# A change to a kernel

A Trainium2 kernel in raw Bass. Each change is traced through the code before it is run; then its result is given, and at the end why.

## The inputs

From the reference program:

~~~python
kernel_name = 'mk_adaln_d2_jaxref_r8_ef5b47'
~~~

The reference program's inputs, by name, type and shape:

~~~text
L0_attn_x: float32 [4, 512, 128]
L0_attn_W_q: float32 [128, 128]
L0_attn_W_dkv: float32 [128, 32]
L0_attn_W_uk: float32 [32, 128]
L0_attn_W_uv: float32 [32, 128]
L0_attn_W_o: float32 [128, 128]
L0_attn_ln_gamma: float32 [32]
L0_attn_ln_beta: float32 [32]
L0_ffn_Wr: float32 [128, 8]
L0_ffn_br: float32 [8]
L0_ffn_W1: float32 [8, 128, 256]
L0_ffn_b1: float32 [8, 256]
L0_ffn_W2: float32 [8, 256, 128]
L0_ffn_b2: float32 [8, 128]
L0_c: float32 [4, 128]
L0_wmod: float32 [128, 768]
L1_attn_w_attn: float32 [384, 128]
L1_attn_b_attn: float32 [384]
L1_attn_la_attn: float32 [32, 128]
L1_attn_lb_attn: float32 [384, 32]
L1_attn_w_proj: float32 [128, 128]
L1_attn_b_proj: float32 [128]
L1_attn_la_proj: float32 [32, 128]
L1_attn_lb_proj: float32 [128, 32]
L1_ffn_Wr: float32 [128, 8]
L1_ffn_W1: float32 [8, 128, 512]
L1_ffn_b1: float32 [8, 512]
L1_ffn_W2: float32 [8, 512, 128]
L1_ffn_b2: float32 [8, 128]
L1_c: float32 [4, 128]
L1_wmod: float32 [128, 768]
~~~

## The kernel

This version passes the check below. Parts that the changes do not touch are left out, as marked.

~~~python
from contextlib import ExitStack
import numpy as np
import concourse.bass as bass
from concourse import mybir
ALU = mybir.AluOpType
ACT = mybir.ActivationFunctionType
AX = mybir.AxisListType.X
F32 = mybir.dt.float32
BF16 = mybir.dt.bfloat16
U32 = mybir.dt.uint32
LAYERS = 2
B, T, C = 4, 512, 128
# ... lines 13 to 15 left out
NH, HD = 16, 8
GH = 4
NG = NH // GH
STEPS = B * NG
# ... lines 20 to 39 left out
def build(nc, a, out):
    with ExitStack() as ctx:
        def sb(name, shape, dt=F32):
            return ctx.enter_context(nc.sbuf_tensor(name, shape, dt))
        def sem(name):
            return ctx.enter_context(nc.semaphore(name))
# ... lines 46 to 48 left out
        hT = sb("hT", [P, B * T])
# ... lines 50 to 53 left out
        before = sb("before", [P, P], BF16)
# ... lines 55 to 60 left out
        cT = sb("cT", [P, LAYERS * B])
        silu = sb("silu", [P, 3, LAYERS * B])
        modT = sb("modT", [P, LAYERS, 6, B])
        gates = sb("gates", [P, LAYERS * B, 2, C])
# ... lines 65 to 69 left out
        wqkv = sb("wqkv", [P, 3 * C])
# ... lines 71 to 74 left out
        bqk = sb("bqk", [P, 2])
        bv = sb("bv", [P, C])
        bproj = sb("bproj", [1, C])
        wo = sb("wo", [P, LAYERS, C])
        wr = sb("wr", [P, LAYERS, NE])
# ... lines 80 to 82 left out
        b1 = [sb(f"b1_{L}", [P, NE, FC[L]]) for L in range(LAYERS)]
# ... lines 84 to 96 left out
        parts = sb("parts", [P, 2, 3, T], BF16)
# ... lines 98 to 106 left out
        rot = sb("rot", [P, 2, T])
        full = sb("full", [P, 2, T])
        gT = sb("gT", [NE, T])
        pw = sb("pw", [P, P_SLOTS, T])
        wmod = pw[:, 0:3, :].rearrange("p a (b n) -> p (a b n)", b=1).rearrange("p (l n) -> p l n", l=LAYERS)
# ... lines 112 to 150 left out
        scr_m = nc.dram_tensor("scr_m", (B, NG, 48, P), BF16, kind="Internal").ap()
        ld_x = [sem(f"ld_x{b}") for b in range(B)]
        ld_small, ld_mod, ld_attn, ld_moe = sem("ld_small"), sem("ld_mod"), sem("ld_attn"), sem("ld_moe")
        ld_latent = sem("ld_latent")
        ld_exp = [sem(f"ld_exp{k}") for k in range(W_SLOTS)]
        tails, pool_init = sem("tails"), sem("pool_init")
        act_silu, dve_silu, setup = sem("act_silu"), sem("dve_silu"), sem("setup")
        swapped, factors, updated = sem("swapped"), sem("factors"), sem("updated")
        pair_full = sem("pair_full")
        bank_full = sem("bank_full")
        ln_stat, ln_mv, ln_ve, ln_rstd = sem("ln_stat"), sem("ln_mv"), sem("ln_ve"), sem("ln_rstd")
        lat_stat, lat_mv, lat_ve, lat_rstd = sem("lat_stat"), sem("lat_mv"), sem("lat_ve"), sem("lat_rstd")
        lat_copied = sem("lat_copied")
        ln_xn, h_ready, latn_ready, latT_ready = sem("ln_xn"), sem("h_ready"), sem("latn_ready"), sem("latT_ready")
        rotated, biased, split, v_ready = sem("rotated"), sem("biased"), sem("split"), sem("v_ready")
        scr_done = [[sem(f"scr_{n}{b}") for b in range(B)] for n in "qk"]
        op_loaded = [[sem(f"op_loaded{i}_{g}") for g in range(NG)] for i in range(2)]
        reduced, msplit, m_copied = sem("reduced"), sem("msplit"), sem("m_copied")
        m_out, m_in = [sem(f"m_out{g}") for g in range(NG)], [sem(f"m_in{g}") for g in range(NG)]
        weights, pv_done, pv_copied = sem("weights"), sem("pv_done"), sem("pv_copied")
        o_step, oT_ready, gated, x_done = sem("o_step"), sem("oT_ready"), sem("gated"), sem("x_done")
        logits_read, route_step, exp_in, exp_out = sem("logits_read"), sem("route_step"), sem("exp_in"), sem("exp_out")
        gate_ready, gT_ready, acc_step, hidden0 = sem("gate_ready"), sem("gT_ready"), sem("acc_step"), sem("hidden0")
        acc_started = sem("acc_started")
        chosen, pos_ready, gsplit, xsplit = sem("chosen"), sem("pos_ready"), sem("gsplit"), sem("xsplit")
        slots_ready, slotsT_ready = sem("slots_ready"), sem("slotsT_ready")
        buf_ready, slot_w_ready = sem("buf_ready"), sem("slot_w_ready")
        hidden1, yT_ready, y_turned, y_split = sem("hidden1"), sem("yT_ready"), sem("y_turned"), sem("y_split")
        summed, stored = sem("summed"), sem("stored")
# ... lines 180 to 184 left out
        n_mod = 16 * (2 + LAYERS)
        n_small = 16 * (len(SMALL) - 2)
        wq_in = a["L0_attn_W_q"]
        attn_loads = [
            (wq[:, 0, :], wq_in), (wuk[:, 0, :], a["L0_attn_W_uk"]), (wuv[:], a["L0_attn_W_uv"]),
            (wdkv[:], a["L0_attn_W_dkv"]), (lnlat[:], a["lnlat"]), (wqkv[:], a["w_attnT"]),
            (la_attn[:], a["L1_attn_la_attn"]), (lb_attn[:], a["lb_attnT"]), (la_proj[:], a["L1_attn_la_proj"]),
            (lb_proj[:], a["lb_projT"]), (bqk[:], a["bqk"]), (bv[:], a["bv"]), (bproj[:], a["bproj"]),
# ... lines 193 to 204 left out
        def _(sp):
            xv = a["L0_attn_x"].rearrange("b (i p) c -> b p i c", p=P)
            for n in SMALL[:2]:
                sp.dma_start(smalls[n][:], a[n]).then_inc(ld_mod, 16)
            for L in range(LAYERS):
                sp.dma_start(wmod[:, L, :], a[f"L{L}_wmod"]).then_inc(ld_mod, 16)
            for b in range(B):
                sp.dma_start(x[:, b * NI:(b + 1) * NI, :], xv[b]).then_inc(ld_x[b], 16)
            for dst, src in attn_loads[:5]:
                sp.dma_start(dst, src).then_inc(ld_latent, 16)
            for n in SMALL[2:]:
                sp.dma_start(smalls[n][:], a[n]).then_inc(ld_small, 16)
            for dst, src in attn_loads[5:]:
                sp.dma_start(dst, src).then_inc(ld_attn, 16)
            sp.wait_ge(ld_small, n_small)
            for b in range(B):
                for tile_, scr in ((tail_q, scr_q), (tail_k, scr_k)):
                    for h0 in (0, NH // 2):
                        sp.dma_start(scr[b, h0:h0 + NH // 2, MAX_ROW:HALF, :], tile_[:]).then_inc(tails, 16)
            sp.dma_start(w1_0, a["L0_ffn_W1"].rearrange("e p n -> p e n")).then_inc(ld_moe, 16)
            for e in range(NE):
                sp.dma_start(w2_0[:, e], a["L0_ffn_W2"][e].rearrange("(k p) n -> p k n", p=P)).then_inc(ld_moe, 16)
            def load_expert(e):
                k = e % W_SLOTS
                if e >= W_SLOTS:
                    sp.wait_ge(y_split, 5 * (e - W_SLOTS + 1))
                sp.dma_start(w1_1[:, k, :], a["L1_ffn_W1"][e]).then_inc(ld_exp[k], 16)
                sp.dma_start(w2_1[:, k], a["L1_ffn_W2"][e].rearrange("(k p) n -> p k n", p=P))\
                  .then_inc(ld_exp[k], 16)
            def write_parts(L, b):
                for n, (scr, order_) in enumerate(((scr_q, Q_PARTS), (scr_k, K_PARTS))):
                    sp.wait_ge(split, 8 * (L * B + b) + 4 * (n + 1))
                    for r, part in enumerate(order_):
                        sp.dma_start(scr[b, :, r * HD:(r + 1) * HD, :], parts[:, n, part, :])\
                          .then_inc(scr_done[n][b], 16)
            def load_operands(L, b):
                sp.wait_ge(scr_done[0][b], 96 * (L + 1))
                sp.wait_ge(scr_done[1][b], 96 * (L + 1))
                for g in range(NG):
                    gs = L * STEPS + b * NG + g
                    if gs >= 2 * NG:
                        sp.wait_ge(pv_done, gs - 2 * NG + 1)
                    for par in range(2):
                        heads = slice(g * GH + par, (g + 1) * GH, 2)
                        rows = slice(par * HALF, (par + 1) * HALF)
                        sp.dma_start(qop[rows, b % 2, 2 * g:2 * g + 2, :],
                                     scr_q[b, heads].rearrange("h r t -> r h t")).then_inc(op_loaded[b % 2][g], 16)
                        sp.dma_start(kop[rows, b % 2, heads, :],
                                     scr_k[b, heads].rearrange("h r t -> r h t")).then_inc(op_loaded[b % 2][g], 16)
            for L in range(LAYERS):
                write_parts(L, 0)
                if L == 0:
                    sp.wait_ge(tails, 16 * 4 * B)
                    sp.wait_ge(pool_init, 4)
# ... lines 259 to 262 left out
                if L == 1:
                    sp.wait_ge(acc_step, B * NE * NI)
# ... lines 265 to 272 left out
            for b in range(B):
                sp.wait_ge(x_done, (2 * LAYERS - 1) * B + b + 1)
                sp.dma_start(ov[b], x[:, b * NI:(b + 1) * NI, :]).then_inc(stored, 16)
            sp.wait_ge(stored, 16 * B)
        @block.gpsimd
        def _(pool):
# ... lines 279 to 284 left out
            def stat(L, half, b):
                n = (2 * L + half) * B + b
                pool.wait_ge(ln_mv, NI * (n + 1))
                nc.gpsimd.tensor_scalar(ve[:, b, :], mv[:, b, :, 1], EPS, None, ALU.add).then_inc(ln_ve, 1)
                pool.wait_ge(ln_ve, n + 1)
                nc.gpsimd.tensor_tensor(rstd[:, b, :], ve[:, b, :], negh[:], ALU.pow).then_inc(ln_rstd, 1)
            def lat(b):
                pool.wait_ge(lat_mv, NI * (b + 1))
                nc.gpsimd.tensor_scalar(lve[:], lmv[:, :, 1], EPS, None, ALU.add).then_inc(lat_ve, 1)
                pool.wait_ge(lat_ve, b + 1)
                nc.gpsimd.tensor_tensor(lrstd[:], lve[:], negh[:], ALU.pow).then_inc(lat_rstd, 1)
            def max_turn(L, s):
                b, g = divmod(s, NG)
                gs = L * STEPS + s
# ... lines 299 to 301 left out
                src = scr_m[b, g].rearrange("(r part k) q -> r part k q", r=2, part=3)
                for par in range(2):
                    row = par * HALF + MAX_ROW
                    pool.dma_start(qop[row:row + 3, b % 2, 2 * g:2 * g + 2, :].rearrange("p j (i q) -> p (j i) q", i=NI),
                                   src[par]).then_inc(m_in[g], 16)
            work = dict(stat=stat, lat=lat, max_turn=max_turn)
# ... lines 308 to 311 left out
        def _(act):
            nb = [0]
            def next_bank():
                nb[0] += 1
                act.wait_ge(bank_full, nb[0])
                return bank[(nb[0] - 1) % 3]
            def modulation():
                act.wait_ge(ld_mod, n_mod)
                nc.scalar.activation(silu[:, 0, :], cT[:], ACT.Exp, scale=-1.0).then_inc(act_silu, 1)
            def turn(L, half, b):
                src = next_bank()
                act.wait_ge(setup, 2)
                nc.scalar.activation(hT[:, b * T:(b + 1) * T], src[:], ACT.Identity,
                                     scale=modT[:, L, 3 * half + 1, b:b + 1],
                                     bias=modT[:, L, 3 * half, b:b + 1]).then_inc(h_ready, 1)
            def lat_turn(b):
                src = next_bank()
# ... lines 329 to 334 stand in the diff
                if u == 0 and gs >= 2:
                    act.wait_ge(pv_done, gs - 1)
                nc.scalar.activation(pw[:, (s % 2) * ST_UNITS + u, :], src[:], ACT.Exp, scale=SCALE)\
                    .then_inc(weights, 1)
            def max_turn(L, s):
                src = next_bank()
                gs = L * STEPS + s
                if gs >= 2:
                    gp = gs - 2
                    act.wait_ge(m_out[gp % NG], 16 * (gp // NG + 1))
                nc.scalar.activation(mT[:, s % 2, :], src[0:48, :].bitcast(BF16)[:, 0:P], ACT.Copy)\
                    .then_inc(m_copied, 1)
            def out_turn(L, b):
                src = next_bank()
                nc.scalar.activation(oT[:], src[:], ACT.Copy).then_inc(oT_ready, 1)
            def weigh_copy(L, s):
                gs = L * STEPS + s
                act.wait_ge(pv_done, gs + 1)
                if gs == 0:
                    act.wait_ge(factors, 4 * LAYERS)
                if gs >= 2:
                    act.wait_ge(o_step, 2 * (gs - 1))
                nc.scalar.activation(oT4[:, gs % 2, :], pvb[:], ACT.Copy).then_inc(pv_copied, 1)
            def route_exp(L, b):
# ... lines 359 to 364 left out
            def hidden(n):
# ... lines 366 to 368 left out
                for f in range(FC[0]):
                    src = next_bank()
                    nc.scalar.activation(pw[:, (n % 3) * FC[0] + f, :], src[:], ACT.Relu,
                                         bias=b1[0][:, e, f:f + 1]).then_inc(hidden0, 1)
            def dispatch(b, k):
                src = next_bank()
                nc.scalar.activation(bufT[:, k * 4:(k + 1) * 4, b, :],
                                     src[:, 0:4 * CAPACITY].rearrange("p (e n) -> p e n", e=4), ACT.Identity,
                                     scale=modT[:, 1, 4, b:b + 1], bias=modT[:, 1, 3, b:b + 1])\
                    .then_inc(buf_ready, 1)
            def slots_turn(b, i):
                src = next_bank()
                nc.scalar.activation(slotsT[b][:, :, i * P:(i + 1) * P],
                                     src[0:CAPACITY, :].bitcast(BF16).rearrange("p (e n) -> p e n", e=NE),
                                     ACT.Copy).then_inc(slotsT_ready, 1)
            def expert_hidden(e):
                for f in range(FC[1]):
                    src = next_bank()
                    nc.scalar.activation(hid1[:, e % 2, f, :], src[:, 0:B * CAPACITY], ACT.Relu,
                                         bias=b1[1][:, e, f:f + 1]).then_inc(hidden1, 1)
            def expert_out(e):
                src = next_bank()
# ... lines 391 to 397 stand in the diff
                    work[name](*at)
        @block.tensor
        def _(pe):
            mm = nc.tensor.matmul
            np_, nb = [0], [0]
            pair_read, bank_read = [None, None], [None, None, None]
            def next_pair(*reader):
                n = np_[0] % 2
                np_[0] += 1
                if pair_read[n]:
                    pe.wait_ge(*pair_read[n])
                pair_read[n] = reader
                return pair[n]
            def next_bank(*reader):
                n = nb[0] % 3
                nb[0] += 1
                if bank_read[n]:
                    pe.wait_ge(*bank_read[n])
                bank_read[n] = reader
                return bank[n]
            def modulation():
                pe.wait_ge(ld_mod, n_mod)
                pe.wait_ge(dve_silu, 4)
                u = next_pair(setup, 1)
                for L in range(LAYERS):
                    for j in range(6):
                        last = mm(u[:, 0, L * 24 + j * B:L * 24 + (j + 1) * B], wmod[:, L, j * C:(j + 1) * C],
                                  silu[:, 2, L * B:(L + 1) * B], start=True, stop=True)
                last.then_inc(pair_full, 1)
            def gate_factors(L):
                u = next_pair(factors, 4 * L + 4)
                gw = wmod[:, L, :].rearrange("p (j k c) -> p k j c", j=2, k=3)[:, 2]
                for b in range(B):
                    last = mm(u[:, b // 2, (b % 2) * 256:(b % 2 + 1) * 256], silu_bc[:, L * B + b, :], gw,
                              start=True, stop=True)
                last.then_inc(pair_full, 1)
            def low_rank():
                pe.wait_ge(ld_attn, n_attn)
                u = next_pair(updated, 2)
                mm(u[:, 0, 0:3 * C], la_attn[:], lb_attn[:], start=True, stop=True)
                mm(u[:, 1, 0:C], la_proj[:], lb_proj[:], start=True, stop=True).then_inc(pair_full, 1)
            def turn(L, half, b):
# ... lines 440 to 442 left out
                dst = next_bank(h_ready, n + 1)
# ... lines 444 to 446 left out
                last.then_inc(bank_full, 1)
            def lat(b):
# ... lines 449 to 451 left out
                u = next_pair(lat_copied, b + 1)
                pe.wait_ge(h_ready, b + 1)
                for i in range(NI):
                    last = mm(u[:, 0, i * LAT:(i + 1) * LAT], hT[:, b * T + i * P:b * T + (i + 1) * P], wdkv[:],
                              start=True, stop=True)
                last.then_inc(pair_full, 1)
            def rotate_q(b):
                u = next_pair(rotated, 6 * b + 2)
                for v in range(2):
                    last = mm(u[:, v, :], wq[:, v, :], hT[:, b * T:(b + 1) * T], start=True, stop=True)
                last.then_inc(pair_full, 1)
            def lat_turn(b):
                dst = next_bank(latT_ready, b + 1)
                pe.wait_ge(latn_ready, NI * (b + 1))
                for i in range(NI):
                    last = nc.tensor.transpose(dst[0:LAT, i * P:(i + 1) * P], latn[:, i, :], ident[:])
                last.then_inc(bank_full, 1)
            def rotate_k(b):
                u = next_pair(rotated, 6 * b + 5)
                pe.wait_ge(latT_ready, b + 1)
                for v in range(2):
                    last = mm(u[:, v, :], wuk[:, v, :], latT[:], start=True, stop=True)
                last.then_inc(pair_full, 1)
# ... lines 475 to 486 stand in the diff
                    dst = u[:, 0, i * C:(i + 1) * C]
                    if L == 0:
                        last = mm(dst, latT[:, i * P:(i + 1) * P], wuv[:], start=True, stop=True)
                    else:
                        last = mm(dst, hT[:, b * T + i * P:b * T + (i + 1) * P], wqkv[:, 2 * C:3 * C],
                                  start=True, stop=True)
                last.then_inc(pair_full, 1)
            def scores_q(L, s, k):
                b, g = divmod(s, NG)
                if k == 0:
                    pe.wait_ge(op_loaded[b % 2][g], 64 * (L * 2 + b // 2 + 1))
                u = next_pair(reduced, 7 * (L * STEPS + s) + REDUCTIONS[k])
# ... lines 499 to 503 left out
                for h, v, i, c0 in jobs:
                    head = g * GH + h
                    n = (i + 1) * P
                    mm(u[:, v, c0:c0 + n], qop[:, b % 2, head // 2, i * P:(i + 1) * P],
                       kop[:, b % 2, head, 0:n], start=True, stop=False)
                    last = mm(u[:, v, c0 + i * P:c0 + n], identb[:], mask_q[:], start=False, stop=True)
                last.then_inc(pair_full, 1)
            def max_turn(L, s):
                dst = next_bank(m_copied, L * STEPS + s + 1)
                pe.wait_ge(msplit, 4 * (L * STEPS + s + 1))
                tb = dst[0:48, :].bitcast(BF16)[:, 0:P]
                nc.tensor.transpose(tb, mparts[:, s % 2].rearrange("p a b c -> p (a b c)"), identb[:])\
                    .then_inc(bank_full, 1)
            def scores_k(L, s, k):
                b, g = divmod(s, NG)
                if k == 0:
                    pe.wait_ge(m_in[g], 32 * (L * B + b + 1))
                dst = next_bank(weights, ST_UNITS * (L * STEPS + s) + k + 1)
                pr, k2 = divmod(k, 5)
                for hh, j, c0 in PAIR_UNITS[k2]:
                    head = g * GH + 2 * pr + hh
                    n = T - j * P
                    mm(dst[:, c0:c0 + n], kop[:, b % 2, head, j * P:(j + 1) * P],
                       qop[:, b % 2, head // 2, j * P:T], start=True, stop=False)
                    last = mm(dst[:, c0:c0 + P], identb[:], mask_k[:], start=False, stop=True)
                last.then_inc(bank_full, 1)
            def weigh(L, s):
                b, g = divmod(s, NG)
                gs = L * STEPS + s
                if g == 0:
                    pe.wait_ge(v_ready, NI * (L * B + b + 1))
# ... lines 535 to 542 left out
                for j in range(NI):
                    for h in range(GH):
                        slot, c0 = where[h, j]
                        col = (g * GH + h) * VW
                        last = mm(pvb[32 * h:32 * h + 32, j * P:T], vaug[:, b * NI + j, col:col + 32],
                                  pw[:, slot, c0:c0 + T - j * P], start=(j == 0), stop=(j == NI - 1))
                last.then_inc(pv_done, 1)
            def normalise(L, s):
                gs = L * STEPS + s
                u = next_pair(o_step, 2 * (gs + 1))
# ... lines 553 to 556 left out
                last.then_inc(pair_full, 1)
            def out_turn(L, b):
                dst = next_bank(oT_ready, L * B + b + 1)
                pe.wait_ge(o_step, 2 * (L * STEPS + (b + 1) * NG))
                for i in range(NI):
                    last = nc.tensor.transpose(dst[:, i * P:(i + 1) * P], o_nat[:, b % 2, i, :], ident[:])
                last.then_inc(bank_full, 1)
            def project(L, b):
                u = next_pair(gated, 2 * L * B + b + 1)
                pe.wait_ge(oT_ready, L * B + b + 1)
                for i in range(NI):
                    dst = u[:, 0, i * C:(i + 1) * C]
                    last = mm(dst, oT[:, i * P:(i + 1) * P], wo[:, L, :], start=True, stop=(L == 0))
                    if L == 1:
                        last = mm(dst, onesf[:], bproj[:], start=False, stop=True)
                last.then_inc(pair_full, 1)
            def logits(L, b):
                if L * B + b == 0:
                    pe.wait_ge(ld_attn, n_attn)
                u = next_pair(logits_read, L * B + b + 1)
                pe.wait_ge(h_ready, (2 * L + 1) * B + b + 1)
                for i in range(NI):
                    last = mm(u[:, 0, i * NE:(i + 1) * NE], hT[:, b * T + i * P:b * T + (i + 1) * P], wr[:, L, :],
                              start=True, stop=True)
                last.then_inc(pair_full, 1)
            def gate_turn(b):
                u = next_pair(gT_ready, b + 1)
# ... lines 584 to 586 left out
                last.then_inc(pair_full, 1)
            def acc_start(b):
                u = next_pair(acc_started, b + 1)
                pe.wait_ge(gT_ready, b + 1)
                for i in range(NI):
                    last = mm(u[:, 0, i * C:(i + 1) * C], gT[:, i * P:(i + 1) * P], b2_0[:], start=True, stop=True)
                last.then_inc(pair_full, 1)
            def position(b):
                u = next_pair(pos_ready, b + 1)
                pe.wait_ge(chosen, 2 * (b + 1))
                for i in range(NI):
                    dst = u[:, 0, i * NE:(i + 1) * NE]
                    last = mm(dst, before[:], sel[:, b * NI + i, :], start=True, stop=(i == 0))
                    for k in range(i):
                        last = mm(dst, ones[:], sel[:, b * NI + k, :], start=False, stop=(k == i - 1))
                last.then_inc(pair_full, 1)
            def hidden(n):
# ... lines 604 to 606 left out
                for f in range(FC[0]):
                    dst = next_bank(hidden0, FC[0] * n + f + 1)
                    mm(dst[:], w1_0[:, e, f * P:(f + 1) * P], hT[:, b * T:(b + 1) * T],
                       start=True, stop=True).then_inc(bank_full, 1)
            def outputs(n):
                b, e = divmod(n, NE)
                u = next_pair(acc_step, NI * (n + 1))
                pe.wait_ge(hidden0, FC[0] * (n + 1))
                for i in range(NI):
                    for f in range(FC[0]):
                        last = mm(u[:, 0, i * C:(i + 1) * C], pw[:, (n % 3) * FC[0] + f, i * P:(i + 1) * P],
                                  w2_0[:, e, f, :], start=(f == 0), stop=(f == FC[0] - 1))
                last.then_inc(pair_full, 1)
            def dispatch(b, k):
# ... lines 621 to 628 left out
                last.then_inc(bank_full, 1)
            def slots_turn(b, i):
# ... lines 631 to 634 left out
                last.then_inc(bank_full, 1)
            def slot_weights(b):
# ... lines 637 to 642 left out
                last.then_inc(pair_full, 1)
            def expert_hidden(e):
# ... lines 645 to 647 left out
                for f in range(FC[1]):
                    dst = next_bank(hidden1, FC[1] * e + f + 1)
                    mm(dst[:, 0:B * CAPACITY], w1_1[:, e % W_SLOTS, f * P:(f + 1) * P],
                       bufT[:, e].rearrange("p b n -> p (b n)"), start=True, stop=True).then_inc(bank_full, 1)
            def expert_out(e):
                dst = next_bank(yT_ready, e + 1)
                pe.wait_ge(hidden1, FC[1] * (e + 1))
                for f in range(FC[1]):
                    last = mm(dst[:, 0:B * CAPACITY], w2_1[:, e % W_SLOTS, f, :], hid1[:, e % 2, f, :],
                              start=(f == 0), stop=(f == FC[1] - 1))
                last.then_inc(bank_full, 1)
            def expert_turn(e):
                if e == 0:
                    pe.wait_ge(pv_copied, LAYERS * STEPS)
# ... lines 662 to 668 left out
            def combine(e):
# ... lines 670 to 674 left out
                for b in range(B):
                    for i in range(NI):
                        for part in range(3):
                            last = mm(pair[b // 2][:, b % 2, i * C:(i + 1) * C], slotsT[b][:, e, i * P:(i + 1) * P],
                                      parts[0:CAPACITY, e % 2, part, b * C:(b + 1) * C],
# ... lines 680 to 683 left out
            work = dict(modulation=modulation, gate_factors=gate_factors, low_rank=low_rank, turn=turn, lat=lat,
                        rotate_q=rotate_q, lat_turn=lat_turn, rotate_k=rotate_k, bias_qk=bias_qk, values=values,
                        scores_q=scores_q, max_turn=max_turn, scores_k=scores_k, weigh=weigh, normalise=normalise,
                        out_turn=out_turn, project=project, logits=logits, gate_turn=gate_turn,
                        acc_start=acc_start, position=position, hidden=hidden, outputs=outputs,
                        dispatch=dispatch, slots_turn=slots_turn, slot_weights=slot_weights,
# ... lines 690 to 694 left out
        def _(v):
            V = nc.vector
            npair = [0]
            def next_pair():
                n = npair[0]
                npair[0] += 1
                v.wait_ge(pair_full, n + 1)
                return pair[n % 2]
            def tiles_of(b):
                return slice(b * NI, (b + 1) * NI)
            def modulation():
                v.wait_ge(act_silu, 1)
                V.tensor_scalar(silu[:, 1, :], silu[:, 0, :], 1.0, None, ALU.add).then_inc(dve_silu, 1)
# ... lines 708 to 712 left out
                V.tensor_copy(silu_bc[:], silu[:, 2, :].unsqueeze(2).to_broadcast([P, LAYERS * B, P]))\
                    .then_inc(dve_silu, 1)
                u = next_pair()
                V.tensor_copy(modT[:], u[:, 0, 0:48].rearrange("p (l j b) -> p l j b", l=LAYERS, j=6))\
                    .then_inc(setup, 1)
                v.wait_ge(setup, 1)
                V.tensor_scalar(modT[:, :, 1::3, :], modT[:, :, 1::3, :], 1.0, None, ALU.add).then_inc(setup, 1)
# ... lines 720 to 725 left out
            def gate_factors(L):
                u = next_pair()
# ... lines 728 to 732 left out
                V.scalar_tensor_tensor(out=gabs, in0=gsign, scalar=-1.0, in1=uv,
                                       op0=ALU.add, op1=ALU.mult).then_inc(factors, 1)
# ... lines 735 to 737 left out
                V.scalar_tensor_tensor(out=gates[:, L * B:(L + 1) * B], in0=gsign, scalar=-1.0,
                                       in1=gabs, op0=ALU.add, op1=ALU.mult).then_inc(factors, 1)
            def low_rank():
                u = next_pair()
                v.wait_ge(ld_attn, n_attn)
                V.scalar_tensor_tensor(out=wqkv[:], in0=u[:, 0, 0:3 * C], scalar=0.5, in1=wqkv[:],
                                       op0=ALU.mult, op1=ALU.add).then_inc(updated, 1)
                V.scalar_tensor_tensor(out=wo[:, 1, :], in0=u[:, 1, 0:C], scalar=0.5, in1=wo[:, 1, :],
                                       op0=ALU.mult, op1=ALU.add).then_inc(updated, 1)
# ... lines 747 to 758 left out
            def norm(L, half, b):
# ... lines 760 to 762 left out
                for i in range(NI):
                    t = b * NI + i
                    V.tensor_scalar(xn[:, t, :], x[:, t, :], mv[:, b, i, 0:1], rstd[:, b, i:i + 1],
                                    ALU.subtract, ALU.mult).then_inc(ln_xn, 1)
            def lat(b):
                u = next_pair()
# ... lines 769 to 774 left out
                    V.bn_stats(lstats[:, i, :], latc[:, i, :]).then_inc(lat_stat, 1)
                for i in range(NI):
                    v.wait_ge(lat_stat, NI * b + i + 1)
                    V.bn_aggr(lmv[:, i, :], lstats[:, i, :]).then_inc(lat_mv, 1)
            def lat_norm(b):
                v.wait_ge(lat_mv, NI * (b + 1))
                v.wait_ge(lat_rstd, b + 1)
                if b:
                    v.wait_ge(latT_ready, b)
# ... lines 784 to 802 stand in the diff
                if b or n:
                    v.wait_ge(split, 8 * b + 4 * n)
                V.tensor_tensor(rot[:, 0, :], u[:, 0, :], cosT[:], ALU.mult).then_inc(rotated, 1)
# ... lines 806 to 825 stand in the diff
                    v.wait_ge(pool_init, 5)
                dst = vaug[:, tiles_of(b), 0:NH * VW].rearrange("p i (h k) -> p i h k", k=VW)[:, :, :, 0:HD]
                src = u[:, 0, :].rearrange("p (i h k) -> p i h k", i=NI, h=NH)
                for i in range(NI):
                    if L == 0:
                        V.tensor_copy(dst[:, i], src[:, i]).then_inc(v_ready, 1)
                    else:
                        V.tensor_tensor(dst[:, i], src[:, i], bv[:].rearrange("p (h k) -> p h k", k=HD), ALU.add)\
                            .then_inc(v_ready, 1)
            def scores_q(L, s, k):
                u = next_pair()
                gs = L * STEPS + s
# ... lines 838 to 852 left out
            def split_max(gs):
                v.wait_ge(reduced, 7 * (gs + 1))
                src, dst = negmax[:, gs % 2].rearrange("p r j i -> p r (j i)"), mparts[:, gs % 2]
                V.tensor_copy(dst[:, :, 0, :], src).then_inc(msplit, 1)
                v.wait_ge(msplit, 4 * gs + 1)
                V.tensor_tensor(mres[:], src, dst[:, :, 0, :], ALU.subtract).then_inc(msplit, 1)
# ... lines 859 to 861 left out
                V.tensor_tensor(dst[:, :, 2, :], mres[:], dst[:, :, 1, :], ALU.subtract).then_inc(msplit, 1)
            def normalise(L, s):
                gs = L * STEPS + s
                b, g = divmod(s, NG)
                u = next_pair()
# ... lines 867 to 874 left out
            def residual(src, L, half, b):
                n = (2 * L + half) * B + b + 1
                gb = gates[:, L * B + b, half, :].unsqueeze(1).to_broadcast([P, NI, C])
                if n == 1:
                    v.wait_ge(factors, 4 * LAYERS)
                else:
                    v.wait_ge(x_done, n - 1)
                V.tensor_tensor(upd[:], src, gb, ALU.mult).then_inc(gated, 1)
                v.wait_ge(gated, n)
                xb = x[:, tiles_of(b), :]
                V.tensor_tensor(xb, xb, upd[:], ALU.add).then_inc(x_done, 1)
            def project(L, b):
                residual(next_pair()[:, 0, :].rearrange("p (i c) -> p i c", i=NI), L, 0, b)
            def logits(L, b):
                ts = tiles_of(b)
                u = next_pair()
                lgp = u[:, 0, 0:NI * NE].rearrange("p (t e) -> p t e", e=NE)
                if L == 0:
                    if b == 0:
                        v.wait_ge(ld_attn, n_attn)
                    V.tensor_tensor(lg[:, ts, :], lgp, br[:].unsqueeze(1).to_broadcast([P, NI, NE]), ALU.add)\
# ... lines 896 to 898 left out
                    V.tensor_tensor(wk[:, 0, ts], top[:, ts, 1], top[:, ts, 0], ALU.subtract).then_inc(exp_in, 1)
                else:
# ... lines 901 to 903 left out
                    V.tensor_tensor(lgs[:, ts, :], lg[:, ts, :], bc(wk[:, 0, ts]), ALU.subtract)\
# ... lines 905 to 922 left out
            def route(L, b):
                ts = tiles_of(b)
                v.wait_ge(exp_out, L * B + b + 1)
                if L == 0:
                    r(V.tensor_scalar(wk[:, 0, ts], wk[:, 1, ts], 1.0, None, ALU.add))
# ... lines 928 to 930 left out
                else:
                    r(V.tensor_reduce(wk[:, 1, ts], ex[:, ts, :], AX, ALU.add))
# ... lines 933 to 939 left out
                if L == 1:
                    V.tensor_tensor(sel[:, ts], oh[:, 0, ts], oh[:, 1, ts], ALU.add).then_inc(chosen, 1)
                    v.wait_ge(chosen, 2 * b + 1)
                    V.tensor_scalar(away[:, ts], sel[:, ts], -FAR, FAR, ALU.mult, ALU.add).then_inc(chosen, 1)
                for k in range(2):
                    r(V.tensor_tensor(oh[:, k, ts], oh[:, k, ts], bc(wts[k]), ALU.mult))
                V.tensor_tensor(gate[:, ts], oh[:, 0, ts], oh[:, 1, ts], ALU.add).then_inc(gate_ready, 1)
            def gate_turn(b):
                u = next_pair()
# ... lines 949 to 951 left out
            def acc_start(b):
                u = next_pair()
                V.tensor_copy(acc[:, tiles_of(b), :], u[:, 0, :].rearrange("p (t c) -> p t c", t=NI))\
                    .then_inc(acc_started, 1)
            def position(b):
                u = next_pair()
                v.wait_ge(chosen, 2 * (b + 1))
                V.tensor_tensor(pos[:, tiles_of(b)], u[:, 0, 0:NI * NE].rearrange("p (t e) -> p t e", e=NE),
                                away[:, tiles_of(b)], ALU.add).then_inc(pos_ready, 1)
            def outputs(n):
                b, e = divmod(n, NE)
                u = next_pair()
# ... lines 964 to 966 left out
                for i in range(NI):
# ... lines 968 to 970 left out
                    V.scalar_tensor_tensor(out=acc[:, t, :], in0=u[:, 0, i * C:(i + 1) * C],
                                           scalar=gate[:, t, e:e + 1], in1=acc[:, t, :],
                                           op0=ALU.mult, op1=ALU.add).then_inc(acc_step, 1)
# ... lines 974 to 976 left out
            def split_gates(b):
# ... lines 978 to 982 left out
                v.wait_ge(gsplit, 4 * b + 1)
                V.tensor_tensor(gres[:], gate[:, ts], gparts[:, ts, :, 0], ALU.subtract).then_inc(gsplit, 1)
                v.wait_ge(gsplit, 4 * b + 2)
                V.tensor_copy(gparts[:, ts, :, 1], gres[:]).then_inc(gsplit, 1)
                v.wait_ge(gsplit, 4 * b + 3)
                V.tensor_tensor(gparts[:, ts, :, 2], gres[:], gparts[:, ts, :, 1], ALU.subtract)\
                    .then_inc(gsplit, 1)
            def split_rows(b):
                v.wait_ge(ln_xn, NI * (3 * B + b + 1))
                if b < 2:
                    v.wait_ge(scr_done[b][B - 1], 96 * LAYERS)
                    v.wait_ge(split, 8 * LAYERS * B)
                else:
                    v.wait_ge(buf_ready, 2 * (b - 1))
                    v.wait_ge(xsplit, 4 * (b - 1))
                src = xn[:, tiles_of(b), :].rearrange("p i c -> p (i c)")
                dst, res = parts[:, b % 2], rot[:, b % 2, :]
                V.tensor_copy(dst[:, 0, :], src).then_inc(xsplit, 1)
                v.wait_ge(xsplit, 4 * b + 1)
                V.tensor_tensor(res, src, dst[:, 0, :], ALU.subtract).then_inc(xsplit, 1)
                v.wait_ge(xsplit, 4 * b + 2)
                V.tensor_copy(dst[:, 1, :], res).then_inc(xsplit, 1)
                v.wait_ge(xsplit, 4 * b + 3)
                V.tensor_tensor(dst[:, 2, :], res, dst[:, 1, :], ALU.subtract).then_inc(xsplit, 1)
            def fill_slots(b):
                v.wait_ge(pos_ready, b + 1)
                if b == 0:
                    v.wait_ge(pv_done, LAYERS * STEPS)
# ... lines 1011 to 1016 left out
            def slot_weights(b):
                u = next_pair()
                V.tensor_reduce(slot_w[0:CAPACITY, :, b], u[0:CAPACITY, 0, 0:3 * NE].rearrange("p (e k) -> p e k", e=NE),
                                AX, ALU.add).then_inc(slot_w_ready, 1)
            def expert_turn(e):
# ... lines 1022 to 1027 left out
                y, res, dst = full[0:CAPACITY, 0, :], rot[0:CAPACITY, 0, :], parts[0:CAPACITY, e % 2]
# ... lines 1029 to 1033 left out
                V.tensor_copy(dst[:, 0, :], y).then_inc(y_split, 1)
                v.wait_ge(y_split, 5 * e + 2)
                V.tensor_tensor(res, y, dst[:, 0, :], ALU.subtract).then_inc(y_split, 1)
                v.wait_ge(y_split, 5 * e + 3)
                V.tensor_copy(dst[:, 1, :], res).then_inc(y_split, 1)
                v.wait_ge(y_split, 5 * e + 4)
                V.tensor_tensor(dst[:, 2, :], res, dst[:, 1, :], ALU.subtract).then_inc(y_split, 1)
            def finish(b):
                v.wait_ge(summed, b + 1)
# ... lines 1043 to 1049 stand in the diff
                        fill_slots=fill_slots, slot_weights=slot_weights, expert_turn=expert_turn, finish=finish)
            for name, *at in ORDER:
                if name in work:
                    work[name](*at)
def with_extras(base, extras):
    out, k = [], 0
    for n, stage in enumerate(base):
        out.append(stage)
        upto = len(extras) * (n + 1) // len(base)
        out += extras[k:upto]
        k = upto
# ... lines 1061 to 1070 stand in the diff
def attention_step(L, s, extras):
    base = []
    later = {0: 0, 2: 1, 4: 2, 6: 3, 8: 4}
    for u in range(ST_UNITS):
# ... lines 1075 to 1081 stand in the diff
        if s and u == 4:
            base.append(("weigh_copy", L, s - 1))
        if s and u == 7:
            base.append(("normalise", L, s - 1))
    return with_extras(base, extras)
def first_scores(L):
    out = []
    for s in range(NG):
        out += [("scores_q", L, s, k) for k in range(5)]
        if s:
            out.append(("max_turn", L, s - 1))
    return out
def attention_stages(L, more):
    out = []
    pending = []
    for s in range(STEPS):
        extras = list(more.get(s, []))
        b, r = divmod(s, NG)
        if b:
            done = routing_stages(L, b - 1)
            extras += {0: [], 1: [("out_turn", L, b - 1)], 2: [("project", L, b - 1)] + done[:1],
                       3: done[1:4]}[r]
        if r == 0 and b > 1:
            extras = routing_stages(L, b - 2)[4:] + extras
        out += attention_step(L, s, extras)
    return out
def tail_stages(L):
    last = routing_stages(L, B - 1)
    return ([("weigh", L, STEPS - 1), ("weigh_copy", L, STEPS - 1)],
            routing_stages(L, B - 2)[4:] + [("normalise", L, STEPS - 1), ("out_turn", L, B - 1),
                                            ("project", L, B - 1)] + last)
def order():
    out = [("modulation",)]
    n = [norm_stages(0, 0, b) for b in range(B)]
# ... lines 1116 to 1123 stand in the diff
    for b in range(B):
        for e in range(NE):
            nth = b * NE + e
            if nth == 0:
                groups.append([("hidden", 0)])
            groups.append(([("hidden", nth + 1)] if nth + 1 < B * NE else []) + [("outputs", nth)])
    flat = groups[0]
    g = groups[1:]
    later = [[("gate_residual", b)] + norm_stages(1, 0, b) + input_stages(1, b) for b in range(B)]
    flat += sum(with_extras(g[0:NE], [[t] for t in tail]), [])
    flat += sum(with_extras(g[NE:2 * NE], [[t] for t in later[0]]), [])
    first = first_scores(1)
    cut = len(first) // 2
# ... lines 1137 to 1143 stand in the diff
               [("slots_turn", b, i) for i in range(NI)] + [("slot_weights", b)]
    out += with_extras(now + dispatch(0) + dispatch(1), tail[:-len(routing_stages(1, B - 1)) + 3])
    out += with_extras(dispatch(2), tail[-len(routing_stages(1, B - 1)) + 3:])
    out += dispatch(3)
    out += [("expert_hidden", 0), ("expert_out", 0), ("expert_hidden", 1)]
    for e in range(NE):
        out.append(("expert_turn", e))
        if e + 1 < NE:
            out.append(("expert_out", e + 1))
# ... lines 1153 to 1157 left out
def kernel(**inputs):
# ... lines 1159 to 1173 left out
    arrays["bqk"] = ins["L1_attn_b_attn"][:2 * C].reshape(2, C).T
# ... lines 1175 to 1177 left out
    for L in range(LAYERS):
# ... lines 1179 to 1205 left out
~~~

## The check

Each version is built for the chip and then run in the instruction-level simulator with its race detector on. The run must end, and the outputs must be finite and agree with the reference within bounds. A version can fail by a data race, a semaphore race, a deadlock, NaN or inf, wrong values, a read of memory that it has not written, or a refusal by the build. The simulator fills memory that was never written with NaN and refuses most reads of bytes that still belong to an earlier tile. The race detector takes semaphore waits and drains, with what follows from them, as order. Queue order serves between TensorE's matmuls and transposes, except in the row-tile case below; on another engine it does not order a compute instruction's write after an earlier compute instruction's read, whatever the distance. It also counts as data races, when nothing orders them, two engines on one PSUM bank and 32-partition quadrant, reads included; two matmuls from different row tiles of one tiling mode into one bank and quadrant; and two Pool instructions in which different Q7 cores both read or both write the same 16 partitions, the cores being counted from each operand's start partition. A wait on an engine's compute instruction covers its earlier compute instructions. Most reads of SBUF or PSUM bytes last written under another tensor's name are refused, padding included.

## Change 1, to the kernel above

~~~diff
--- before.py
+++ after.py
@@ -329,6 +329,27 @@
                 act.wait_ge(ld_latent, n_latent)
                 nc.scalar.activation(latT[:], src[0:LAT, :], ACT.Identity, scale=lnlat[:, 0:1],
                                      bias=lnlat[:, 1:2]).then_inc(latT_ready, 1)
+            def bias_qk(b):
+                for n in range(2):
+                    src = next_bank()
+                    act.wait_ge(split, 8 * (B + b))
+                    nc.scalar.activation(full[:, n, :], src[:], ACT.Identity, bias=bqk[:, n:n + 1])\
+                        .then_inc(biased, 1)
+            def split_part(L, b, n, k):
+                if k % 2:
+                    return
+                base = 8 * (L * B + b) + 4 * n
+                if k == 0:
+                    if L == 0:
+                        act.wait_ge(rotated, 6 * b + 3 * n + 3)
+                    else:
+                        act.wait_ge(biased, 2 * b + n + 1)
+                    if L * B + b:
+                        act.wait_ge(scr_done[n][(b - 1) % B], 96 * (L + (b > 0)))
+                    nc.scalar.activation(parts[:, n, 0, :], full[:, n, :], ACT.Copy).then_inc(split, 1)
+                else:
+                    act.wait_ge(split, base + 2)
+                    nc.scalar.activation(parts[:, n, 1, :], rot[:, n, :], ACT.Copy).then_inc(split, 1)
             def scores_k(L, s, u):
                 src = next_bank()
                 gs = L * STEPS + s
@@ -391,7 +412,7 @@
                 nc.scalar.activation(oT4[:, e % 2, 0:B * CAPACITY], src[:, 0:B * CAPACITY], ACT.Identity,
                                      bias=b2_1[:, e:e + 1]).then_inc(yT_ready, 1)
             work = dict(modulation=modulation, turn=turn, lat_turn=lat_turn, scores_k=scores_k,
-                        max_turn=max_turn, out_turn=out_turn, weigh_copy=weigh_copy, route_exp=route_exp, hidden=hidden, dispatch=dispatch,
+                        bias_qk=bias_qk, split_part=split_part, max_turn=max_turn, out_turn=out_turn, weigh_copy=weigh_copy, route_exp=route_exp, hidden=hidden, dispatch=dispatch,
                         slots_turn=slots_turn, expert_hidden=expert_hidden, expert_out=expert_out)
             for name, *at in ORDER:
                 if name in work:
@@ -475,12 +496,11 @@
             def bias_qk(b):
                 if b == 0:
                     pe.wait_ge(updated, 2)
-                u = next_pair(biased, 2 * (b + 1))
                 pe.wait_ge(h_ready, 2 * B + b + 1)
                 for v in range(2):
-                    last = mm(u[:, v, :], wqkv[:, v * C:(v + 1) * C], hT[:, b * T:(b + 1) * T],
-                              start=True, stop=True)
-                last.then_inc(pair_full, 1)
+                    dst = next_bank(biased, 2 * b + v + 1)
+                    mm(dst[:], wqkv[:, v * C:(v + 1) * C], hT[:, b * T:(b + 1) * T],
+                       start=True, stop=True).then_inc(bank_full, 1)
             def values(L, b):
                 u = next_pair(v_ready, NI * (L * B + b + 1))
                 for i in range(NI):
@@ -784,19 +804,16 @@
                 for i in range(NI):
                     V.tensor_scalar(latn[:, i, :], latc[:, i, :], lmv[:, i, 0:1], lrstd[:, i:i + 1],
                                     ALU.subtract, ALU.mult).then_inc(latn_ready, 1)
-            def split_parts(L, b, n):
+            def split_part(L, b, n, k):
+                if k % 2 == 0:
+                    return
                 base = 8 * (L * B + b) + 4 * n
-                if L * B + b:
-                    pb = (b - 1) % B
-                    v.wait_ge(scr_done[n][pb], 96 * (L + (b > 0)))
-                src = full[:, n, :]
-                V.tensor_copy(parts[:, n, 0, :], src).then_inc(split, 1)
-                v.wait_ge(split, base + 1)
-                V.tensor_tensor(rot[:, n, :], src, parts[:, n, 0, :], ALU.subtract).then_inc(split, 1)
-                v.wait_ge(split, base + 2)
-                V.tensor_copy(parts[:, n, 1, :], rot[:, n, :]).then_inc(split, 1)
-                v.wait_ge(split, base + 3)
-                V.tensor_tensor(parts[:, n, 2, :], rot[:, n, :], parts[:, n, 1, :], ALU.subtract).then_inc(split, 1)
+                v.wait_ge(split, base + k)
+                if k == 1:
+                    V.tensor_tensor(rot[:, n, :], full[:, n, :], parts[:, n, 0, :], ALU.subtract).then_inc(split, 1)
+                else:
+                    V.tensor_tensor(parts[:, n, 2, :], rot[:, n, :], parts[:, n, 1, :], ALU.subtract)\
+                        .then_inc(split, 1)
             def rotate(b, n):
                 u = next_pair()
                 done = 6 * b + 3 * n
@@ -806,20 +823,10 @@
                 V.tensor_tensor(rot[:, 1, :], u[:, 1, :], sinT[:], ALU.mult).then_inc(rotated, 1)
                 v.wait_ge(rotated, done + 2)
                 V.tensor_tensor(full[:, n, :], rot[:, 0, :], rot[:, 1, :], ALU.add).then_inc(rotated, 1)
-                v.wait_ge(rotated, done + 3)
-                split_parts(0, b, n)
             def rotate_q(b):
                 rotate(b, 0)
             def rotate_k(b):
                 rotate(b, 1)
-            def bias_qk(b):
-                u = next_pair()
-                v.wait_ge(split, 8 * (B + b))
-                for n in range(2):
-                    V.tensor_scalar(full[:, n, :], u[:, n, :], bqk[:, n:n + 1], None, ALU.add).then_inc(biased, 1)
-                for n in range(2):
-                    v.wait_ge(biased, 2 * b + n + 1)
-                    split_parts(1, b, n)
             def values(L, b):
                 u = next_pair()
                 if L * B + b == 0:
@@ -1043,7 +1050,7 @@
                 residual(pair[b // 2][:, b % 2, :].rearrange("p (i c) -> p i c", i=NI), 1, 1, b)
             work = dict(modulation=modulation, swap_halves=swap_halves, gate_factors=gate_factors,
                         low_rank=low_rank, stat=stat, norm=norm, lat=lat, rotate_q=rotate_q, lat_norm=lat_norm,
-                        rotate_k=rotate_k, bias_qk=bias_qk, values=values, scores_q=scores_q, normalise=normalise,
+                        rotate_k=rotate_k, split_part=split_part, values=values, scores_q=scores_q, normalise=normalise,
                         project=project, logits=logits, route=route,
                         gate_turn=gate_turn, acc_start=acc_start, position=position, outputs=outputs,
                         gate_residual=gate_residual, split_gates=split_gates, split_rows=split_rows,
@@ -1061,10 +1068,14 @@
     return out
 def norm_stages(L, half, b):
     return [("stat", L, half, b), ("norm", L, half, b), ("turn", L, half, b)]
+def split_stages(L, b, n):
+    return [("split_part", L, b, n, k) for k in range(4)]
 def input_stages(L, b):
     if L == 0:
-        return [("lat", b), ("rotate_q", b), ("lat_norm", b), ("lat_turn", b), ("rotate_k", b), ("values", L, b)]
-    return [("bias_qk", b), ("values", L, b)]
+        return [("lat", b), ("rotate_q", b), ("lat_norm", b)] + split_stages(L, b, 0) + \
+               [("lat_turn", b), ("rotate_k", b)] + split_stages(L, b, 1) + [("values", L, b)]
+    queries, keys = split_stages(L, b, 0), split_stages(L, b, 1)
+    return [("bias_qk", b)] + [stage for two in zip(queries, keys) for stage in two] + [("values", L, b)]
 def routing_stages(L, b):
     out = norm_stages(L, 1, b) + [("logits", L, b), ("route_exp", L, b), ("route", L, b)]
     return out + ([("gate_turn", b), ("acc_start", b)] if L == 0 else [("position", b)])
@@ -1075,7 +1086,7 @@
         base.append(("scores_k", L, s, u))
         if u in later and s + NG < STEPS:
             base.append(("scores_q", L, s + NG, later[u]))
-        if u == 1 and s + NG - 1 < STEPS:
+        if u == 3 and s + NG - 1 < STEPS:
             base.append(("max_turn", L, s + NG - 1))
         if s and u == 3:
             base.append(("weigh", L, s - 1))
@@ -1116,8 +1127,8 @@
     out += n[0][:1] + n[1][:1] + n[0][1:] + [("swap_halves",)] + input_stages(0, 0) + n[1][1:] + n[2][:1] + input_stages(0, 1)
     out += with_extras(first_scores(0), n[3][:1] + n[2][1:] + n[3][1:] +
                         [("gate_factors", 0), ("gate_factors", 1), ("low_rank",)])
-    out += attention_stages(0, {0: input_stages(0, 2)[:3], 1: input_stages(0, 2)[3:],
-                                4: input_stages(0, 3)[:3], 5: input_stages(0, 3)[3:]})
+    out += attention_stages(0, {0: input_stages(0, 2)[:7], 1: input_stages(0, 2)[7:],
+                                4: input_stages(0, 3)[:7], 5: input_stages(0, 3)[7:]})
     now, tail = tail_stages(0)
     out += now
     groups = []
@@ -1137,7 +1148,7 @@
     flat += sum(with_extras(g[2 * NE:3 * NE], [[t] for t in later[1] + first[:cut]]), [])
     flat += sum(with_extras(g[3 * NE:], [[t] for t in later[2] + first[cut:]]), [])
     out += flat
-    out += attention_stages(1, {0: later[3][:3], 1: later[3][3:5], 2: later[3][5:]})
+    out += attention_stages(1, {0: later[3][:5], 1: later[3][5:10], 2: later[3][10:]})
     now, tail = tail_stages(1)
     def dispatch(b):
         return [("split_gates", b), ("split_rows", b), ("fill_slots", b), ("dispatch", b, 0), ("dispatch", b, 1)] + \
~~~

### Trace

1. The hunks in order.
 - ACT gains `bias_qk` (reads a `bank`, writes `full[:, n]`, increments `biased`) and `split_part` for k = 0 and 2 (writes `parts[:, n, 0]` and `parts[:, n, 1]`, increments `split`).
 - The ACT work table gains both names.
 - PE `bias_qk` moves from a pair to two banks, guarded by `biased`.
 - DVE `split_parts` becomes `split_part` for k = 1 and 3 (`rot[:, n]`, `parts[:, n, 2]`).
 - DVE `rotate` loses its wait and its call, and DVE `bias_qk` goes.
 - The DVE work table changes to match.
 - `split_stages` is new. `input_stages` lists them in sequence for layer 0 and zips queries with keys for layer 1.
 - `max_turn` moves from u == 1 to u == 3.
 - The slices become `[:7]`/`[7:]`, and `[:5]`, `[5:10]`, `[10:]`.

2. ACT operands. `bqk[:, n:n + 1]` is a [P, 1] bias and `src[:]` is a PSUM bank that ACT may read. The Copy outputs are bf16 into SBUF, so the rule on narrow PSUM writes does not apply. `bqk` is loaded under `ld_attn`. PE `low_rank` waits `n_attn`, its pair leads DVE to `updated`, PE `bias_qk` waits `updated` at b = 0, and ACT then waits `bank_full`. The load is ordered before the bias read.

3. Bank rotation. PE takes two banks in `bias_qk`, with readers `biased` 2b+1 and 2b+2. ACT calls `next_bank()` twice at the same ORDER place and increments `biased` once for each. For b = 0 the values are 1 and 2, for b = 3 they are 7 and 8. The pair call is gone from PE and from DVE alike, so both sequences stay aligned.

4. Layer 0, b = 0, n = 0. Is the order intact now that the wait on `rotated` is gone from DVE? ACT k = 0 waits `rotated` 3 and raises `split` to 1. DVE k = 1 waits 1, subtracts into `rot[:, 0]`, and raises it to 2. ACT k = 2 waits 2 and raises it to 3. DVE k = 3 waits 3 and raises it to 4. `full` reaches DVE k = 1 through ACT's own wait. Then `rotate(0, 1)` waits `split` 4 before it overwrites `rot`, which covers ACT's read. With n = 1 the base is 4 and the values 5 to 8 follow in the same way. A middle trip, b = 2, n = 0: `rotate` waits 16, and the stage waits are 17, 18 and 19. The last, b = 3, n = 1: base 28, ending at 32. Each increment is preceded by a wait for the one before it, so layer 0 closes.

5. Reuse of `parts` in layer 0. ACT k = 0 at b = 1 waits `scr_done[n][0]` at 96, which is six DMAs of 16. DVE k = 3 has no such wait of its own, but its wait on `split` base+3 follows ACT's increments, issued after that wait. The DMAs are ordered before DVE's write as well.

6. List lengths. Layer 0 `input_stages` has 3 + 4 + 2 + 4 + 1 = 14 stages, split 7 and 7. Layer 1 has 1 + 8 + 1 = 10. `later[3]` has 1 + 3 + 10 = 14, cut at 5 and 10. No stage is lost or doubled.

7. Layer 1 order. `zip(queries, keys)` gives (n0,k0), (n1,k0), (n0,k1), (n1,k1), (n0,k2), (n1,k2), (n0,k3), (n1,k3). Do the waits, based on `base = 8 * (L * B + b) + 4 * n`, fit this order? At L = 1, b = 0 the bases are 32 for n = 0 and 36 for n = 1, and `split` stands at 32 after layer 0.
 - ACT (n0,k0) waits `biased` 1: `split` becomes 33.
 - ACT (n1,k0) waits `biased` 2: it becomes 34.
 - DVE (n0,k1) waits 33: one more, 35 in total.
 - DVE (n1,k1) waits base + k = 36 + 1 = 37.
 - ACT (n0,k2) waits 32 + 2 = 34: it becomes 36.
 - ACT (n1,k2) waits 36 + 2 = 38.

8. Can anything else raise `split` past 36? The printed increments of `split` are those in `split_part` alone. DVE is blocked at 37, so its k = 3 stages behind that wait cannot run. ACT is blocked at 38, so nothing behind it runs either. Both queues issue in order. The only increments left for this batch are (n1,k1), (n1,k2), (n0,k3) and (n1,k3), all at or behind the two blocked waits. The value 36 is final whatever the timing. SP in `write_parts(1, 0)` may pass its wait for 36 for the queries, although `parts[:, 0, 2, :]` has not been written anew, and it then waits for 40 for ever.

9. Does a race come earlier? ACT (n0,k2) waits only 34, and ACT's own two Copies already supply 33 and 34. So the wait does not need DVE's write of `rot[:, 0, :]`, which ACT then reads. The increments of ACT (n1,k0) and DVE (n0,k1) are also unordered. This is a possible data race.

10. Timing of that race. `later[0]` has 14 stages spread over NE groups. If NE is 8, as the 24-column spacing does not settle and the constant's line is left out, (n0,k1) follows the fourth group and (n0,k2) the fifth. At least one further `hidden` group then runs on ACT first: FC[0] activations of 512 columns at roughly 0.6 µs or more each. DVE's `outputs` work is short, so its subtraction would normally be finished and the semaphore at 35 when ACT waits for 34. The read would then see the new data. A detector that takes all increments seen so far as order would stay silent, and a stricter one would object. This fault depends on the schedule and on how the detector counts.

11. `max_turn` at u == 3. It now follows `scores_q(…, 1)` in ORDER. PE and ACT take the bank at the same ORDER place, and `m_in` is first needed by `scores_k` of step s + 3. The move itself creates no cycle among the printed lines. The body of `split_max`'s caller is left out.

12. Weighing. Layer 0 closes by its strictly serial `split` chain. In layer 1, at the first batch, the zipped order needs 37 on DVE and 38 on ACT while the count stops at 36, a hang certain on every schedule. The loose wait for 34 comes slightly earlier and could be reported as a race, but only possibly. The forecast is a deadlock, with a data race on `rot` as the alternative.

Verdict before the run: it deadlocks (chance of passing: 2 in 100).

### Result

The version failed with a data race.

~~~text
RaceCondition: Single-core race (core 0)
READ(rot) without proper synchronization with prior op WRITE(rot) which is DVE instruction #591, but this READ is only synchronized with DVE instructions through #582.
Prior Instruction I-8506 : DVE TensorTensor wait:S[split]>=33 out=[dt.float32@rot_set:[[1024, 128], [1, 512]]] in=[dt.float32@full_set:[[1024, 128], [1, 512]], dt.bfloat16@parts_set:[[3072, 128], [1, 512]]] op=AluOpType.subtract  update:S[split]++1
Current Instruction I-1277 : ACT Activation wait:S[split]>=34 out=[dt.bfloat16@parts_set+512:[[3072, 128], [1, 512]]] in=[dt.float32@rot_set:[[1024, 128], [1, 512]], 0, 1, 0] func=ActivationFunctionType.Copy  update:S[split]++1
~~~

## Trying a fix

Step 9 found this fault: ACT I-1277 is the k2 Copy whose wait for 34 does not count DVE #591 (I-8506, wait 33), the writer of `rot`. A repair must number layer 1's `split` waits by the zipped order, in `write_parts` too, which also removes step 7's stop.

~~~diff
--- before.py
+++ after.py
@@ -234,5 +234,5 @@
             def write_parts(L, b):
                 for n, (scr, order_) in enumerate(((scr_q, Q_PARTS), (scr_k, K_PARTS))):
-                    sp.wait_ge(split, 8 * (L * B + b) + 4 * (n + 1))
+                    sp.wait_ge(split, 8 * (L * B + b) + (4 * (n + 1) if L == 0 else 7 + n))
                     for r, part in enumerate(order_):
                         sp.dma_start(scr[b, :, r * HD:(r + 1) * HD, :], parts[:, n, part, :])\
@@ -349,5 +349,5 @@
                     nc.scalar.activation(parts[:, n, 0, :], full[:, n, :], ACT.Copy).then_inc(split, 1)
                 else:
-                    act.wait_ge(split, base + 2)
+                    act.wait_ge(split, base + 2 if L == 0 else 8 * (B + b) + 4)
                     nc.scalar.activation(parts[:, n, 1, :], rot[:, n, :], ACT.Copy).then_inc(split, 1)
             def scores_k(L, s, u):
@@ -809,5 +809,5 @@
                     return
                 base = 8 * (L * B + b) + 4 * n
-                v.wait_ge(split, base + k)
+                v.wait_ge(split, base + k if L == 0 else 8 * (B + b) + 2 * k)
                 if k == 1:
                     V.tensor_tensor(rot[:, n, :], full[:, n, :], parts[:, n, 0, :], ALU.subtract).then_inc(split, 1)
~~~

At L = 1, b = 0, DVE waits 34, ACT 36 and DVE 38, so each wait counts both increments of every earlier k. SP takes queries at 39 and keys at 40. The zip and the eight increments per batch stay, so `bias_qk` and `split_rows` still fit. The remaining risks are left-out waits on a middle value of `split`, and a race hidden elsewhere in the change; neither shows in the printed lines. Chance of passing: 87 in 100.

The patched version passed the check.

The run confirms the renumbered `split` waits; the patched version was not run on a chip. It cures the fault but orders more than needed: DVE's (n0,k1) also waits for ACT's (n1,k0), ACT's (n0,k2) for DVE's (n1,k1), and DVE's (n0,k3) for ACT's (n1,k2), so within a batch the two chains no longer overlap on ACT and DVE. "A repair must number" is too strong: `queries + keys` in `input_stages`, giving up the zip, would fit the old values if ACT's (n1,k0) in layer 1 also waited for `split` at its `base`. Without that wait its increment could meet SP's wait for the queries before DVE's (n0,k3) has written `parts[:, 0, 2, :]`. Neither form was run.

## Why change 1 failed

By the check, only waits and what follows from them order two engines. Before the change DVE took every step, queries before keys, so each value had one meaning. The Trainium skill's architecture overview calls unsynced access to the same memory a real hazard, so a chip could read stale `rot`; it would also hang, DVE needing 37 while `split` stops at 36 (from the code, not run).

The trace in hindsight. Step 9 named the exact pair, but step 12 ranked it below the hang. Step 10 did the damage: "A detector that takes all increments seen so far as order would stay silent". It let likely timing excuse a wait that does not imply DVE's write, although the check counts waits and what follows from them. Step 12 then put the hang first, while calling the weak wait slightly earlier. The missing order is as certain as the hang, and the read is issued before ACT's blocked wait for 38, so it is met first.

Step 10 also miscounts. With NE assumed to be 8, 14 extras over 8 groups give the cut points 1, 3, 5, 7, 8, 10, so (n0,k1) at index 7 follows the fifth group and (n0,k2) at index 9 the sixth, not the fourth and fifth.

Steps 7 and 8 recount correctly. That second fault is absent from the patched version: (n1,k1) waits 34, which the two k = 0 Copies supply.

To carry over. When two chains that share one counter are interleaved across engines, check for each wait whether the waiting engine's own increments or the other chain's can meet it without the producer; if so, and no other wait or drain, nor what follows from them, orders the access after the producer, count it as a race whatever the timing, and rank it before a hang that lies behind it.
